# A change to a kernel

A Trainium2 kernel in raw Bass. Each change is traced through the code before it is run; then its result is given, and at the end why.

## The inputs

From the reference program:

~~~python
kernel_name = 'mk_adaln_d1_jaxref_r4_f00bca'
_drawn_inputs = setup_inputs
def setup_inputs(seed: int=0):
    np.random.seed(seed)
    _w = jnp.asarray
    def _L0_attn_setup():
        import jax, jax.numpy as jnp
        import numpy as np
        EPS = 1e-08
        def _combine(c1, c2):
            a1, b1 = c1
            a2, b2 = c2
            return (a1 * a2, a2 * b1 + b2)
        key = jax.random.key(seed)
        ks = jax.random.split(key, 5)
        B, S, D = (4, 512, 256)
        H = 2 * D
        x = jax.random.normal(ks[0], (B, S, D), dtype=jnp.float32)
        rms_scale = jnp.ones((D,), dtype=jnp.float32)
        split_scale = jax.random.uniform(ks[1], (D,), dtype=jnp.float32)
        W_K = jax.random.normal(ks[2], (D, H), dtype=jnp.float32) * D ** (-0.5)
        W_ugg = jax.random.normal(ks[3], (D, 3 * H), dtype=jnp.float32) * D ** (-0.5)
        W_out = jax.random.normal(ks[4], (H, D), dtype=jnp.float32) * H ** (-0.5)
        return {'x': x, 'rms_scale': rms_scale, 'split_scale': split_scale, 'W_K': W_K, 'W_ugg': W_ugg, 'W_out': W_out}
    _L0_attn_in = _L0_attn_setup()
    def _L0_ffn_setup():
        import jax, jax.numpy as jnp
        import numpy as np
        N_EMBED = 256
        FFN_HIDDEN = 1024
        NUM_EXPERTS = 8
        TOP_K = 2
        key = jax.random.key(seed)
        ks = jax.random.split(key, 8)
        d, f, E = (N_EMBED, FFN_HIDDEN, NUM_EXPERTS)
        s_d = 1.0 / np.sqrt(d)
        s_f = 1.0 / np.sqrt(f)
        return {'x': jax.random.normal(ks[0], (2, 512, d), dtype=jnp.float32), 'Wg': jax.random.uniform(ks[1], (d, E), jnp.float32, -s_d, s_d), 'bg': jax.random.uniform(ks[2], (E,), jnp.float32, -s_d, s_d), 'W1': jax.random.uniform(ks[3], (E, d, f), jnp.float32, -s_d, s_d), 'b1': jax.random.uniform(ks[4], (E, f), jnp.float32, -s_d, s_d), 'W2': jax.random.uniform(ks[5], (E, f, d), jnp.float32, -s_f, s_f), 'b2': jax.random.uniform(ks[6], (E, d), jnp.float32, -s_f, s_f)}
    _L0_ffn_in = _L0_ffn_setup()
    _L0_c = _w((lambda *s: np.random.randn(*s).astype(np.float32) * 0.05)(4, 256))
    _L0_wmod = _w((lambda *s: np.random.randn(*s).astype(np.float32) * 0.05)(256, 6 * 256) * 256 ** (-0.5))
    _d = {'L0_attn_x': _L0_attn_in['x'], 'L0_attn_rms_scale': _L0_attn_in['rms_scale'], 'L0_attn_split_scale': _L0_attn_in['split_scale'], 'L0_attn_W_K': _L0_attn_in['W_K'], 'L0_attn_W_ugg': _L0_attn_in['W_ugg'], 'L0_attn_W_out': _L0_attn_in['W_out'], 'L0_ffn_Wg': _L0_ffn_in['Wg'], 'L0_ffn_bg': _L0_ffn_in['bg'], 'L0_ffn_W1': _L0_ffn_in['W1'], 'L0_ffn_b1': _L0_ffn_in['b1'], 'L0_ffn_W2': _L0_ffn_in['W2'], 'L0_ffn_b2': _L0_ffn_in['b2'], 'L0_c': _L0_c, 'L0_wmod': _L0_wmod}
    _x0 = _d['L0_attn_x']
    _d['L0_attn_x'] = jax.random.normal(jax.random.fold_in(jax.random.key(seed), 1), (4, 1024, 256), dtype=_x0.dtype)
    del _x0
    return _d
def setup_inputs(seed=0):
    import zlib
    import numpy as np
    out = dict(_drawn_inputs(seed))
    spreads = {'L0_attn_rms_scale': (1.0, 0.6)}
    factors = {'L0_attn_split_scale': 4.433,
     'L0_attn_W_K': 8.0,
     'L0_ffn_bg': 8.0,
     'L0_ffn_b1': 25.42,
     'L0_ffn_b2': 8.0}
    for name, (base, spread) in spreads.items():
        noise = np.random.default_rng([zlib.crc32(name.encode()), seed]).standard_normal(out[name].shape)
        drawn = base * np.exp(spread * noise) if base else spread * noise
        out[name] = jnp.asarray(drawn.astype(out[name].dtype))
    for name, factor in factors.items():
        out[name] = (out[name] * factor).astype(out[name].dtype)
    return out
~~~

## The kernel

This version passes the check below. Parts that the changes do not touch are left out, as marked.

~~~python
from contextlib import ExitStack
import concourse.bass as bass
from concourse import mybir
F32 = mybir.dt.float32
F32R = mybir.dt.float32r
BF16 = mybir.dt.bfloat16
I32 = mybir.dt.int32
ALU = mybir.AluOpType
ACT = mybir.ActivationFunctionType
AX = mybir.AxisListType.X
D = 256
H = 512
E = 8
# ... lines 14 to 16 left out
TE = 256
# ... lines 18 to 20 left out
NB = 4
TOK = NG * T
CAP = TOK
MAGIC = 0x5F3759DF
NE0, NE = 5, 8
SPARE = E * CAP + E * 256
SENT = 16 * 8
KINDS = (("k_ready", 0), ("in_gated", 2), ("scanned", 1), ("o_gated", 3))
X_LOADED = ("x_loaded0", "x_loaded1", "x_loaded2")
SEMAPHORES = (
    "x_loaded0", "x_loaded1", "x_loaded2", "wk_loaded", "wugg_loaded", "wout_loaded", "wmod_loaded", "wmod2_loaded",
    "vec_loaded", "gate_loaded", "b2_loaded0", "b2_loaded1", "const_made", "iota_made", "vec_turned", "vec_copied", "c_sigmoid",
    "c_silu", "scale_made", "mod_made", "mod0_copied", "mod_copied", "mod_guarded", "mod_written", "mod_loaded0",
    "mod_loaded1", "mod_loaded2", "zero_made", "pads_zeroed", "w_high", "w_low", "wout_gated",
    "x_stats", "x_scaled", "h_ready", "h_squared", "rms_ready", "xn_ready", "xn_turned", "xn_high", "xn_low",
    "hx_ready", "main_done", "in_gated", "k_ready", "out_gated", "u_gated", "w_ready", "scanned",
    "o_gated", "projected", "x2_ready", "x2_stored0", "x2_stored1",
    "x2_summed", "x2_mean", "x2_squared", "x2_stats", "x2_scaled", "x2_scaled_last", "h2_ready", "h2_ready_last", "h2_turned", "h2t_copied", "logits_done",
# ... lines 39 to 45 stand in the diff
def build(nc, x, rms, split, W_K, W_ugg, W_out, Wg, bg, W1, b1, W2, b2, c, wmod, out):
    x_rows = x.rearrange("b s d -> (b s) d")
    out_rows = out.rearrange("b s d -> (b s) d")
    Xd = nc.dram_tensor("disp_x", (SPARE + 128, DW), F32, kind="Internal").ap()
    Xm = Xd.rearrange("r (q c) -> (r q) c", c=MW)
    modd = nc.dram_tensor("mod_rows", (NB, 6 * D), F32, kind="Internal").ap()
    def rows(t, g):
        return t[g * T:(g + 1) * T, :].rearrange("(j p) d -> p j d", p=128)
    with ExitStack() as ctx:
        def sb(stack, name, shape, dt=F32):
            return stack.enter_context(nc.sbuf_tensor(name, shape, dt))
        h2all = sb(ctx, "h2all", [128, 4 * NG, DW])
        wraw0 = sb(ctx, "wraw", [128, 4096])
        mb = sb(ctx, "mb", [128, 3, 6 * D])
        x2b = sb(ctx, "x2b", [128, 2, 4, D])
        ident = sb(ctx, "ident", [128, 128])
        upper = sb(ctx, "upper", [128, 128], BF16)
        ones = sb(ctx, "ones", [128, 128], BF16)
# ... lines 64 to 109 left out
        tp = [ctx.enter_context(nc.psum_tensor(f"tp{i}", [128, 512], F32)) for i in range(2)]
        mm = [ctx.enter_context(nc.psum_tensor(f"mm{i}", [128, 512], F32)) for i in range(4)]
# ... lines 112 to 117 left out
        nom = sb(ctx, "nom", [128, 2])
# ... lines 119 to 137 left out
        fh = sb(ctx, "fh", [128, 2, TE], F32R)
        fl = sb(ctx, "fl", [128, 2, TE], F32R)
        gbr = sb(ctx, "gbr", [128, 2, D])
        with ExitStack() as mixing:
            WH = sb(mixing, "WH", [128, 2, 2048], F32R)
            WL = sb(mixing, "WL", [128, 2, 2048], F32R)
            xh[1] = sb(mixing, "xh1", [128, 2, T], F32R)
            xl[1] = sb(mixing, "xl1", [128, 2, T], F32R)
            xb[1] = sb(mixing, "xb1", [128, 4, D])
            hb[2] = sb(mixing, "hb2", [128, 4, D])
            ob = sb(mixing, "ob", [128, T])
            og = sb(mixing, "og", [128, 2, T])
            sqk = sb(mixing, "sqk", [128, 4, D])
            wog[1] = sb(mixing, "wog1", [128, 4, D])
            hb[3] = sb(mixing, "hb3", [128, 4, D])
            kb = sb(mixing, "kb", [128, 4, T + 1])
            sgi = sb(mixing, "sgi", [128, 2, T])
            cy = sb(mixing, "cy", [128, 4])
        SH[1] = sb(ctx, "SH1", [128, 4096], F32R)
        SL[1] = sb(ctx, "SL1", [128, 4096], F32R)
        hl = sb(ctx, "hl", [128, NF, TE], F32R)
# ... lines 159 to 164 stand in the diff
        mtmp = x2f[0:NB, 6 * D:8 * D].rearrange("p (a d) -> p a d", a=2)
        h2f = h2all[:, :, :].rearrange("p a d -> p (a d)")
        wmod_sb = h2f[:, 0:12 * D].rearrange("p (c n) -> p c n", c=2)
        zfill = h2all[:, 31, :]
        wraw = [wraw0[:, :], h2f[:, 0:4096]]
        wat = wraw[0].rearrange("p (c n) -> p c n", c=2)
        em8 = iof[:, 0:32].rearrange("p (j e) -> p j e", j=4)
        ebase = iof[:, 32:64].rearrange("p (j e) -> p j e", j=4)
        thr = iof[:, 64:176].rearrange("p (e m) -> p e m", e=E)
        tq = iof[:, 176:178]
        nom0 = iof[:, 178:180]
        p32 = iof[:, 196:204].rearrange("p (h i) -> p h i", h=2)
        fills = iof[:, 204:207]
        rowsT = tp[0][:, :].rearrange("p (k t) -> p k t", k=2)
        dump = iof[:, 180:196].rearrange("p (j e) -> p j e", j=2)
        S = {name: ctx.enter_context(nc.semaphore("s_" + name)) for name in SEMAPHORES}
        own = {"dve_a": 0, "dve_b": 0, "dve_c": 0, "act_own": 0, "pool_own": 0}
        def past(e, name, n):
# ... lines 183 to 222 left out
        def split_high(e, n, q):
# ... lines 224 to 226 left out
            done = S["split_high1" if q < 4 else "split_high2"]
            if q < 4 and n >= 2:
                e.tensor_copy(SH[n % 2][:, r], wraw[n % 2][:, r]).then_inc(done, 1)
            else:
                e.activation(SH[n % 2][:, r], wraw[n % 2][:, r], ACT.Copy).then_inc(done, 1)
        def split_low(e, n, q):
            r = slice(q * 512, (q + 1) * 512)
            e.wait_ge(S["split_high1" if q < 4 else "split_high2"], 4 * n + q % 4 + 1)
            e.tensor_tensor(SL[n % 2][:, r], wraw[n % 2][:, r], SH[n % 2][:, r].bitcast(F32), ALU.subtract)\
                .then_inc(S["split_low1" if q < 4 else "split_low2"], 1)
        def split_done(e, n):
            e.wait_ge(S["split_low1"], 4 * (n + 1))
            e.wait_ge(S["split_low2"], 4 * (n + 1))
        def counts_of(e):
            rs = [e.alloc_register(f"counts{h}") for h in range(2)]
            for h in range(2):
                e.reg_load(rs[h], kpk[0:1, h:h + 1])
            return rs
        def count_of(e, rs, n):
            k, half = (e.alloc_register(f"{name}{n}") for name in ("tiles", "half"))
            e.reg_alu(half, rs[n // (E // 2)], 5 * (n % (E // 2)), ALU.logical_shift_right)
            e.reg_alu(k, half, 1, ALU.logical_shift_right)
            e.reg_alu(k, k, 15, ALU.bitwise_and)
            e.reg_alu(half, half, 1, ALU.bitwise_and)
# ... lines 251 to 260 stand in the diff
        def counter(e, engine, names):
            now = dict.fromkeys(names, 0)
            rl = {}
            def grow(name, by):
                if rl:
                    e.reg_add(rl[name], rl[name], by)
                else:
                    now[name] += by
            def due(name, by=0):
                if by:
                    grow(name, by)
                if rl:
                    e.wait_ge(S[name], rl[name])
                    if engine in ("pool", "sp"):
                        e.sem_inc(S["tick_" + engine], 1)
                elif now[name]:
                    e.wait_ge(S[name], now[name])
            def to_registers():
                for name in names:
                    r = e.alloc_register(f"{engine}_{name}")
                    e.reg_mov(r, now[name])
                    rl[name] = r
            return due, grow, to_registers
# ... lines 284 to 287 left out
        def sp_program(e):
            def load_w1(n):
                raw = wraw[n % 2]
                e.dma_start(raw[:, 0:2048].rearrange("p (c n) -> p c n", c=2),
                            W1[n].rearrange("(c p) n -> p c n", p=128)).then_inc(S[f"raw_loaded{n % 2}"], 16)
            def load_w2(n):
                raw = wraw[n % 2]
# ... lines 295 to 320 left out
            for n in range(E):
                e.dma_start(Xd[n * CAP:n * CAP + 128, :], zfill).then_inc(S["pads_zeroed"], 16)
# ... lines 323 to 328 left out
            load_w1(0)
# ... lines 330 to 333 left out
            for g in range(NG):
# ... lines 335 to 340 left out
                if g == NG - 1:
                    e.wait_ge(S["sent0"], 4 * SENT)
                    load_w1(1)
# ... lines 344 to 346 left out
            r_pos, r_at, r_last, r_end, r_spare = (e.alloc_register("sp_" + k) for k in ("pos", "at", "last", "end", "spare"))
            r_late = [e.alloc_register("sp_late0"), e.alloc_register("sp_late1")]
            due, grow, to_registers = counter(e, "sp", ("rows_turned", "meta_copied"))
            def rows_at(n):
                e.reg_alu(r_at, r_pos, r_last, ALU.min)
                e.reg_add(r_at, r_at, n * CAP)
                e.reg_add(r_pos, r_pos, 128)
                return Xd[bass.ds(e.snap(r_at, min_val=0, max_val=E * CAP - 128), 128), :]
            def early_rows():
                e.reg_alu(r_at, r_pos, r_last, ALU.min)
                e.reg_alu(r_at, r_at, r_spare, ALU.max)
                e.reg_add(r_pos, r_pos, 128)
                return Xd[bass.ds(e.snap(r_at, min_val=0, max_val=SPARE), 128), :]
            def load(n):
                for j in range(2):
                    e.dma_start(xin[:, j, :], rows_at(n)).then_inc(S["rows_loaded"], 16)
            def early_load():
                for j in range(2):
                    e.dma_start(xin[:, j, :], early_rows()).then_inc(S["rows_loaded"], 16)
            def bound(q):
                e.reg_load(r_end, boundi[0:1, q:q + 1])
                e.reg_add(r_last, r_end, -128)
                e.reg_alu(r_spare, r_last, 31, ALU.arith_shift_right)
                e.reg_alu(r_spare, r_spare, SPARE, ALU.bitwise_and)
            e.reg_mov(r_pos, 0)
            e.wait_ge(S["first_bound"], 1)
            bound(0)
            e.wait_ge(S["sent0"], 4 * SENT)
            e.wait_ge(S["sent4"], SENT)
            e.wait_ge(S["pads_sent0"], 32)
            e.wait_ge(S["main_done"], 16 * (NG - 1))
            early_load()
            store_x2(NG - 1)
            for i in range(1, NE):
                e.reg_alu(r_pos, r_pos, r_end, ALU.min)
                due("rows_turned", 1)
                due("meta_copied", 1)
                if i == 3:
                    e.wait_ge(S["second_bound"], 1)
                    e.wait_ge(S["sent5"], SENT)
                    bound(1)
                if i == NE0:
                    e.reg_mov(r_late[0], r_pos)
                    bound(2)
                    e.reg_add(r_end, r_end, CAP)
# ... lines 392 to 401 stand in the diff
                    e.wait_ge(S["x2_stored0"], 16 * (NG // 2))
                    e.wait_ge(S["x2_stored1"], 16 * (NG // 2))
                    e.dma_start(b2b[:, 1:E, :].rearrange("p e d -> p (e d)"),
                                b2[1:E, :].rearrange("e d -> (e d)").partition_broadcast(128)).then_inc(S["b2_loaded1"], 16)
            e.reg_alu(r_pos, r_pos, r_end, ALU.min)
            e.reg_add(r_late[1], r_pos, -CAP)
            e.reg_mov(r_pos, r_late[0])
            e.wait_ge(S["counts_ready"], 1)
            e.reg_load(r_last, nmint[0:1, 0:1])
            e.wait_ge(S["sent6"], 2 * SENT)
            e.wait_ge(S["counts_ready"], 2)
            ks = counts_of(e)
            to_registers()
            for n in range(E):
                if n == 1:
                    e.wait_ge(S["pads_done"], 1)
                if n:
                    e.reg_load(r_last, nmint[0:1, n:n + 1])
                    e.reg_mov(r_pos, r_late[1] if n == 1 else 0)
                def tile(first, parts):
# ... lines 422 to 430 stand in the diff
                if n and n + 2 < E:
                    load_w2(n + 2)
            due("rows_turned", 1)
            due("meta_copied", 1)
            for j in range(2):
                e.dma_start(xin[:, j, :], Xd[0:128, :]).then_inc(S["rows_loaded"], 16)
        def pool_program(e):
            e.memset(ident[:, :], 0.0).then_inc(S["const_made"], 1)
            e.memset(upper[:, :], 1.0).then_inc(S["const_made"], 1)
            e.memset(ones[:, :], 1.0).then_inc(S["const_made"], 1)
            e.memset(zcol[:, :], 0.0).then_inc(S["const_made"], 1)
            e.wait_ge(S["const_made"], 4)
            e.affine_select(out=ident[:, :], in_=ident[:, :], compare_op=ALU.not_equal, fill=1.0, base=0,
                            pattern=[[-1, 128]], channel_multiplier=1).then_inc(S["const_made"], 1)
            e.affine_select(out=upper[:, :], in_=upper[:, :], compare_op=ALU.is_gt, fill=0.0, base=0,
                            pattern=[[1, 128]], channel_multiplier=-1).then_inc(S["const_made"], 1)
            e.memset(csum[:, :], 0.0).then_inc(S["const_made"], 1)
            e.memset(zfill, 0.0).then_inc(S["zero_made"], 1)
            e.iota(ioi[:, 0:32].rearrange("p (j e) -> p j e", j=4), [[0, 4], [1, E]], base=-8,
                   channel_multiplier=0).then_inc(S["iota_made"], 1)
            e.iota(ioi[:, 32:64].rearrange("p (j e) -> p j e", j=4), [[0, 4], [CAP, E]], base=0,
                   channel_multiplier=0).then_inc(S["iota_made"], 1)
            e.iota(ioi[:, 64:176].rearrange("p (e m) -> p e m", e=E), [[0, E], [TE, 14]], base=2 * TE,
                   channel_multiplier=0).then_inc(S["iota_made"], 1)
            e.iota(ioi[:, 176:178], [[128, 2]], base=-127, channel_multiplier=1).then_inc(S["iota_made"], 1)
            e.iota(ioi[:, 180:196].rearrange("p (j e) -> p j e", j=2), [[128, 2], [256, E]], base=E * CAP,
                   channel_multiplier=1).then_inc(S["iota_made"], 1)
            for i in range(E // 2):
                e.memset(p32[:, :, i], float(32 ** i)).then_inc(S["iota_made"], 1)
            e.iota(ioi[:, 178:180], [[128, 2]], base=0, channel_multiplier=0).then_inc(S["iota_made"], 1)
            for i in range(3):
                e.memset(iof[:, 204 + i:205 + i], float((i + 1) * TE)).then_inc(S["iota_made"], 1)
            e.memset(bounds[:, 0:1], 0.0).then_inc(S["iota_made"], 1)
            e.memset(bounds[:, 6:7], float(CAP)).then_inc(S["iota_made"], 1)
# ... lines 465 to 520 left out
            def ln2_modulate_half(half):
                g = NG - 1
                b = g // 2
                e.wait_ge(S["x2_scaled_last"], half + 1)
                hv = h2all[:, 4 * g + 2 * half:4 * g + 2 * half + 2, 0:D]
                link(e, e.tensor_tensor(hv, hv, bc(mod(b, 4), 2), ALU.mult), "pool_own")
                e.tensor_tensor(hv, hv, bc(mod(b, 3), 2), ALU.add).then_inc(S["h2_ready_last"], 1)
            def send(g, half):
# ... lines 529 to 533 left out
                for j in range(4 * g + 2 * half, 4 * g + 2 * half + 2):
# ... lines 535 to 565 left out
            due, grow, to_registers = counter(e, "pool", ("y_ready", "meta_copied", "y_sent0", "y_sent1", "gb_loaded"))
# ... lines 567 to 581 left out
            def add_second():
                due("y_sent0", 16)
                add(1)
                grow("y_sent1", 16)
# ... lines 586 to 606 left out
            with e.If_ne(r_few, 0):
# ... lines 608 to 613 left out
            to_registers()
            for n in range(E):
                def tile(first, parts):
                    if first and n + 1 < E:
                        e.wait_ge(S["split_low1"], 4 * (n + 2))
                        e.wait_ge(S["split_low2"], 4 * (n + 1) + 1)
                        for q in range(5, 8):
                            split_low(e, n + 1, q)
                    add_first()
                    if parts == 2:
                        due("y_ready", 1)
                    gather()
                    if parts == 2:
                        add_second()
                    else:
                        grow("y_sent0", 16)
                if n:
                    tile(True, 2)
                more_tiles(e, ks, n, tile)
            due("gb_loaded", 32)
            due("y_sent0")
            due("y_sent1")
        def act_program(e):
            due, grow, to_registers = counter(e, "act", ("layer1_done", "layer2_done", "rows_turned"))
            def weights_high(part, k):
                cols = kinds_of(part)
                e.wait_ge(S[("wk_loaded", "wugg_loaded")[part]], 16)
                e.wait_ge(S["scale_made"], 1)
                e.activation(WH[:, k, cols], wat[:, k, cols], ACT.Copy, scale=sv[:, k:k + 1]).then_inc(S["w_high"], 1)
            def mod_rows(n):
                e.wait_ge(S["mod_made"], n + 3)
                e.activation(modr[:, n * 512:(n + 1) * 512], mm[n][0:NB, :], ACT.Copy).then_inc(S["mod_copied"], 1)
            def ln1_scale(g):
                e.wait_ge(S["x_stats"], g + 1)
                past(e, "x2_ready", g - 3)
                for j in range(4):
                    i = e.activation(hb[g % 4][:, j, :], xb[g % 3][:, j, :], ACT.Identity,
                                     scale=rsn[:, g % 2, 0, j:j + 1], bias=rsn[:, g % 2, 1, j:j + 1])
                i.then_inc(S["x_scaled"], 1)
            def ln1_square(g):
                e.wait_ge(S["h_ready"], g + 1)
                past(e, "rms_ready", g - 1)
                past(e, "h_squared", g)
                for j in range(4):
                    i = e.activation(sqj[:, j, :], hb[g % 4][:, j, :], ACT.Square, accum_out=ss[:, g % 2, j:j + 1])
                i.then_inc(S["h_squared"], 1)
            def ln1_xn(g):
                e.wait_ge(S["rms_ready"], g + 1)
                past(e, "xn_turned", 2 * g)
                for j in range(4):
                    i = e.activation(xnb[:, j, :], hb[g % 4][:, j, :], ACT.Copy, scale=rin[:, g % 2, j:j + 1])
                i.then_inc(S["xn_ready"], 1)
            def xn_high(g):
                for k in range(2):
                    e.wait_ge(S["xn_turned"], 2 * g + k + 1)
                    past(e, "main_done", 16 * (g - 1))
                    e.activation(xh[g % 2][:, k, :], tp[k][:, :], ACT.Copy).then_inc(S["xn_high"], 1)
            def gates_in(g, hc):
# ... lines 672 to 674 left out
                link(e, e.activation(kb[:, hc, 0:1], kb[:, hc, T:T + 1] if g % 2 else zcol[:, :], ACT.Copy), "act_own")
                e.wait_ge(S["main_done"], 4 * n + 1)
                e.activation(kb[:, hc, 1:T + 1], mm[0][:, :], ACT.Sigmoid).then_inc(S["k_ready"], 1)
                e.wait_ge(S["main_done"], 4 * n + 2)
                past(e, "u_gated", n - 1)
                e.activation(sgi[:, n % 2, :], mm[1][:, :], ACT.Sigmoid).then_inc(S["in_gated"], 1)
            def gate_out(g, hc):
                n = 4 * g + hc
                e.wait_ge(S["main_done"], 4 * n + 4)
                e.activation(mm[3][:, :], mm[3][:, :], ACT.Sigmoid).then_inc(S["out_gated"], 1)
# ... lines 685 to 699 left out
            def ln2_scale_half(half):
                g = NG - 1
                e.wait_ge(S["x2_stats"], NG)
                for j in range(2 * half, 2 * half + 2):
# ... lines 704 to 706 left out
                if half:
                    e.sem_inc(S["x2_scaled"], 1)
            def h2t_copy(g):
                past(e, "logits_done", g)
                for k in range(2):
                    e.wait_ge(S["h2_turned"], 2 * g + k + 1)
                    e.activation(h2T[:, k, :], tp[k][:, :], ACT.Copy).then_inc(S["h2t_copied"], 1)
            def h2t_copy_half(g, half):
                past(e, "logits_done", g)
                e.wait_ge(S["h2_turned"], 2 * g + half + 1)
                e.activation(h2T[:, :, half * 256:(half + 1) * 256], tp[1][:, :].rearrange("p (k t) -> p k t", k=2), ACT.Copy)\
                    .then_inc(S["h2t_copied"], 1)
            def gate_sigmoid(g):
                e.wait_ge(S["gate_diff"], g + 1)
                past(e, "weights_ready", g)
                if g < NG - 2:
                    e.activation(sgw[:, :, :], exw[:, :, :], ACT.Sigmoid).then_inc(S["gate_sigmoid"], 1)
                else:
                    e.activation(sgw[:, :, :], exw[:, :, :], ACT.Tanh, scale=0.5).then_inc(S["gate_sigmoid"], 1)
            def high_rows():
                due("rows_turned", 1)
                e.activation(fh[:, :, :], rowsT, ACT.Copy).then_inc(S["rows_high"], 1)
            e.wait_ge(S["const_made"], 4)
            e.activation(gl[:, :], zcol[:, :], ACT.Sigmoid)
            e.wait_ge(S["vec_turned"], 1)
            e.activation(vT[:, :], tp[0][:, 0:76], ACT.Copy).then_inc(S["vec_copied"], 1)
            e.wait_ge(S["vec_copied"], 1)
            e.activation(sgc[:, :], vT[:, 68:76], ACT.Sigmoid).then_inc(S["c_sigmoid"], 1)
            ln1_scale(0)
            weights_high(0, 0)
            weights_high(0, 1)
            mod_rows(0)
            ln1_square(0)
            weights_high(1, 0)
            weights_high(1, 1)
            ln1_xn(0)
            mod_rows(1)
            mod_rows(2)
            xn_high(0)
            for g in range(NG):
                gates_in(g, 0)
                if g >= 2:
                    h2t_copy(g - 2)
# ... lines 750 to 792 left out
            def gelu(n, f, parts):
                c_ = slice(0, 128 * parts)
                due("layer1_done", 1)
                due("layer2_done", 1)
                bias = vT[:, n * NF + f:n * NF + f + 1]
                e.activation(hh[:, f, c_], mm[f % 4][:, c_], ACT.Gelu_apprx_tanh, bias=bias)
                e.activation(mm[f % 4][:, c_], mm[f % 4][:, c_], ACT.Gelu_apprx_tanh, bias=bias)\
# ... lines 800 to 817 left out
                        gate_sigmoid(g - 1)
                    if i == 1 and f == 6:
                        h2t_copy_half(g, 0)
                    if i == 2 and f == 0:
                        h2t_copy_half(g, 1)
                    if i == 3 and f == 0:
                        gate_sigmoid(g)
                    if i == 1 and f in (4, 5):
                        split_high(e, 1, f)
                    if i == 2 and f in (2, 4):
                        split_high(e, 1, 5 + f // 2)
                    if i == 2 and f == 6:
                        split_high(e, 1, 0)
                    if i == 3 and f in (2, 4, 6):
                        split_high(e, 1, f // 2)
                high_rows()
            e.wait_ge(S["counts_ready"], 2)
            ks = counts_of(e)
# ... lines 836 to 841 stand in the diff
                            split_high(e, n + 1, f)
                    high_rows()
                if n:
# ... lines 845 to 851 stand in the diff
                e.wait_ge(S["w_low"], 4)
                if n == 0:
                    e.wait_ge(S["mod_copied"], 3)
                    e.wait_ge(S["mod0_copied"], 2)
                for q in range(2 * part, 2 * part + 2):
                    emptied, kind = KINDS[q]
                    past(e, emptied, n)
                    c0 = kind * H + hc * 128
                    for k in range(2):
                        for t, (a, b) in enumerate(((WH, xh), (WH, xl), (WL, xh))):
                            i = e.matmul(mm[q][:, :], a[:, k, c0:c0 + 128], b[g % 2][:, k, :],
                                         start=(k == 0 and t == 0), stop=(k == 1 and t == 2))
                    i.then_inc(S["main_done"], 1)
            def main(g, hc):
                main_part(g, hc, 0)
                main_part(g, hc, 1)
            def turn_xn(g):
                e.wait_ge(S["xn_ready"], g + 1)
# ... lines 870 to 896 left out
            def turn_h2_half(g, half):
                if g == NG - 1:
                    e.wait_ge(S["h2_ready_last"], half + 1)
# ... lines 900 to 902 left out
                e.wait_ge(S["h2t_copied"], 2 * g + half)
                for k in range(2):
                    for j in range(2):
                        i = e.transpose(tp[1][:, k * 256 + j * 128:k * 256 + (j + 1) * 128],
                                        h2all[:, 4 * g + 2 * half + j, k * 128:(k + 1) * 128], ident[:, :])
# ... lines 908 to 929 left out
                    i = e.matmul(at_base(g), ones[:, :], csum[:, :], start=True, stop=True, skip_group_check=True)
                if g == NG - 1:
                    for j in range(4):
                        e.matmul(at_totals(), ones[:, :], selb[:, j, :], start=(j == 0), stop=False, skip_group_check=True)
                    i = e.matmul(at_totals(), ones[:, :], csum[:, :], start=False, stop=True, skip_group_check=True)
                i.then_inc(S["ranked"], 1)
            def turn():
                due("rows_loaded", 32)
                for k in range(2):
                    for j in range(2):
                        i = e.transpose(rowsT[:, k, j * 128:(j + 1) * 128], xin[:, j, k * 128:(k + 1) * 128], ident[:, :])
                i.then_inc(S["rows_turned"], 1)
            def layer1(n, f):
                w1h, w1l = (t[n % 2][:, 0:2048].rearrange("p (c n) -> p c n", c=2) for t in (SH, SL))
                if f >= 4:
                    due("hidden_low", 1)
                for k in range(2):
                    for t, (a, b) in enumerate(((w1h, fh), (w1h, fl), (w1l, fh))):
# ... lines 948 to 953 stand in the diff
                    due("hidden_low", 1)
                for j in range(parts):
                    for t, (a, b) in enumerate(((hh, w2h), (hh, w2l), (hl, w2h))):
                        i = e.matmul(yb[0][:, j * D:(j + 1) * D], a[:, f, j * 128:(j + 1) * 128], b[:, f, :],
                                     start=(f == 0 and j == 0 and t == 0), stop=(f == NF - 1 and t == 2),
                                     skip_group_check=True)
                i.then_inc(S["layer2_done"], 1)
            e.wait_ge(S["const_made"], 6)
            e.wait_ge(S["vec_loaded"], 64)
            e.transpose(tp[0][:, 0:76], vrow[:, :], ident[0:76, 0:76]).then_inc(S["vec_turned"], 1)
            e.wait_ge(S["c_silu"], 1)
            e.wait_ge(S["wmod_loaded"], 16)
            for to, c0 in ((mm[3], D), (yb[0], 0)):
                for k in range(2):
                    i = e.matmul(to[:, 0:D], scT[:, k, 0:1].to_broadcast([128, 128]), wmod_sb[:, k, c0:c0 + D],
                                 start=(k == 0), stop=(k == 1))
                i.then_inc(S["mod_made"], 1)
            for n in range(3):
                if n == 1:
                    e.wait_ge(S["wmod2_loaded"], 16)
                for k in range(2):
                    i = e.matmul(mm[n][0:NB, :], scT[:, k, :], wmod_sb[:, k, n * 512:(n + 1) * 512],
# ... lines 976 to 1005 left out
            e.sem_inc(S["layer2_done"], NF)
            e.wait_ge(S["split_low1"], 4)
            for i in range(NE):
                n = early(i)
                if i == NE0:
                    split_done(e, 1)
                due("rows_low", 1)
                for f in range(NF):
# ... lines 1014 to 1016 left out
                    layer1(n, f)
# ... lines 1018 to 1022 left out
                    if i == 0 and f == 4:
                        e.wait_ge(S["split_low2"], 4)
# ... lines 1025 to 1029 left out
                    if i == 2 and f == 0:
                        turn_h2_half(g, 1)
                    if i == 2 and f == 2:
                        logits(g)
                    if i == 3 and f == 0:
                        rank(g)
                    if f >= 4:
                        if f == 4 and i:
                            due("y_taken", 1)
                        layer2(n, f - 4, 2)
                layer2(n, NF - 4, 2)
                turn()
                for f in range(NF - 3, NF):
                    layer2(n, f, 2)
            e.wait_ge(S["counts_ready"], 2)
            ks = counts_of(e)
            to_registers()
            for n in range(E):
                if n:
# ... lines 1049 to 1057 stand in the diff
                            layer2(n, f - lag, parts)
                    layer2(n, NF - lag, parts)
                    turn()
                    for f in range(NF - lag + 1, NF):
                        layer2(n, f, parts)
                if n:
                    tile(True, 2)
                more_tiles(e, ks, n, tile)
        def dve_program(e):
            due, grow, to_registers = counter(e, "dve", ("gelu_done", "rows_high", "layer2_done", "y_taken", "y_sent0", "y_sent1",
                                                         "rows_loaded", "gb_loaded", "dve_d"))
            def rsqrt(v, y, a):
                yield from lk(e, e.tensor_scalar(a.bitcast(I32), v.bitcast(I32), 1, None, ALU.logical_shift_right), "dve_a")
                yield from lk(e, e.tensor_scalar(y.bitcast(I32), a.bitcast(I32), -1, MAGIC, ALU.mult, ALU.add), "dve_a")
                for _ in range(3):
                    yield from lk(e, e.tensor_tensor(a, y, y, ALU.mult), "dve_a")
                    yield from lk(e, e.scalar_tensor_tensor(a, a, -0.5, v, ALU.mult, ALU.mult), "dve_a")
                    yield from lk(e, e.scalar_tensor_tensor(y, a, 1.5, y, ALU.add, ALU.mult), "dve_a")
            def moments(src, q, y, free, free_n, ready):
# ... lines 1077 to 1123 left out
            def low_rows():
                due("rows_high", 1)
                e.tensor_tensor(fl[:, :, :], rowsT, fh[:, :, :].bitcast(F32), ALU.subtract).then_inc(S["rows_low"], 1)
            def columns():
                due("rows_loaded", 32)
                e.tensor_reduce(xm[:, :, :], xin[:, :, D:DW].unsqueeze(3), AX, ALU.max).then_inc(S["meta_copied"], 1)
            def recur(g, hc):
# ... lines 1131 to 1133 left out
                e.tensor_tensor(mm[2][:, :], mm[2][:, :], sgi[:, n % 2, :], ALU.mult).then_inc(S["u_gated"], 1)
                e.wait_ge(S["k_ready"], n + 1)
                e.wait_ge(S["u_gated"], n + 1)
                e.scalar_tensor_tensor(mm[2][:, :], kb[:, hc, 1:T + 1], 1.0, mm[2][:, :], ALU.subtract, ALU.mult)\
                    .then_inc(S["w_ready"], 1)
                e.wait_ge(S["w_ready"], n + 1)
                e.tensor_tensor_scan(ob[:, :], kb[:, hc, 0:T], mm[2][:, :], cy[:, hc:hc + 1] if g % 2 else 0.0,
# ... lines 1141 to 1144 left out
                e.tensor_tensor(og[:, n % 2, :], ob[:, :], mm[3][:, :], ALU.mult).then_inc(S["o_gated"], 1)
# ... lines 1146 to 1169 left out
            def top2(g):
# ... lines 1171 to 1175 left out
                def first(src, mx, to):
# ... lines 1177 to 1183 left out
                yield from first(Lg[:, :, :], m1, sel1)
                yield from lk(e, e.scalar_tensor_tensor(rt[:, 1, :, :], sel1, -3e38, Lg[:, :, :], ALU.mult, ALU.add), "dve_b")
                yield from lk(e, e.tensor_reduce(m2, rt[:, 1, :, :], AX, ALU.max), "dve_b")
                yield from first(rt[:, 1, :, :], m2, sel2)
# ... lines 1188 to 1209 left out
            def place(g):
# ... lines 1211 to 1228 left out
                if g == NG - 2:
# ... lines 1230 to 1233 left out
                    e.tensor_scalar(bounds[:, 7:10], fills, base[:, 1, 1:2], float(CAP), ALU.min, ALU.add)
# ... lines 1235 to 1248 left out
            def pads_go(n0, n1):
# ... lines 1250 to 1254 left out
                e.tensor_scalar(prei[:, :, n0:n1], t, float(DW // MW), float(D // MW), ALU.mult, ALU.add)\
# ... lines 1256 to 1276 left out
            def tile_counts():
                e.tensor_scalar(less[:, 0:1], bounds[:, 5:6], float(TE), None, ALU.subtract)
                yield
                yield from lk(e, e.tensor_scalar(less[:, 1:2], bounds[:, 9:10], float(CAP), None, ALU.subtract), "dve_a")
# ... lines 1281 to 1291 left out
            e.tensor_scalar(mb[:, 0, D:2 * D], mm[3][:, 0:D], 1.0, None, ALU.add).then_inc(S["mod0_copied"], 1)
# ... lines 1293 to 1341 left out
            def hidden(f, parts):
                w_ = slice(0, 128 * parts)
                due("gelu_done", 1)
                e.tensor_tensor(hl[:, f, w_], mm[f % 4][:, w_], hh[:, f, w_].bitcast(F32), ALU.subtract)\
                    .then_inc(S["hidden_low"], 1)
            def row_weights(f, end, following):
                if f in range(1, 6):
                    due("dve_d", 1)
                if f == 0:
                    mark(e.tensor_tensor(a, at, nom[:, :].unsqueeze(2).to_broadcast([128, 2, 2]), ALU.is_ge))
                if f == 1:
                    mark(e.scalar_tensor_tensor(b, at, end, a, ALU.is_lt, ALU.mult))
                if f == 2:
                    mark(e.tensor_tensor(c_, b, xm[:, :, 0:2], ALU.mult))
                if f == 3:
                    mark(e.tensor_reduce(wB[:, :], c_, AX, ALU.add))
                if f == 4:
                    mark(following())
                if f == 5:
                    mark(e.tensor_reduce(tokn[:, :], xm[:, :, 4].bitcast(I32).unsqueeze(2), AX, ALU.max))
            def result(b2row, parts, fresh):
                due("layer2_done", NF)
                e.tensor_tensor(ytmp[:, 0:parts, :], yb[0][:, 0:parts * D].rearrange("p (j d) -> p j d", j=parts),
                                bc(b2row, parts), ALU.add).then_inc(S["y_taken"], 1)
                due("y_taken", 1)
                for j in range(parts):
# ... lines 1368 to 1374 left out
            grow("layer2_done", NF)
            mark(e.tensor_tensor(nom[:, :], nom0, bounds[:, 0:1].to_broadcast([128, 2]), ALU.add))
# ... lines 1377 to 1382 left out
            for i in range(NE):
# ... lines 1384 to 1387 left out
                for f in range(NF):
                    hidden(f, 2)
                    row_weights(f, bounds[:, q:q + 1], lambda: e.tensor_tensor(
                        nom[:, :], nom0, bounds[:, following:following + 1].to_broadcast([128, 2]), ALU.add))
# ... lines 1392 to 1422 left out
                low_rows()
                due("gb_loaded", 32)
                columns()
                if i == 0:
                    weave(choice)
                    some(4, spread)
                if i == 2:
                    weave(second)
                result(b2b[:, 1, :] if early(i) else b2e[:, :], 2, i == 0)
            ks = counts_of(e)
            to_registers()
            for n in range(E):
                if n == 1:
                    mark(e.tensor_tensor(nom[:, :], nom0, bounds[:, 9:10].to_broadcast([128, 2]), ALU.add))
                    due("dve_d", 1)
                elif n:
                    mark(e.tensor_scalar(nom[:, :], nom0, float(n * CAP), None, ALU.add))
                    due("dve_d", 1)
# ... lines 1441 to 1447 stand in the diff
                            if f in range(1, 6):
                                split_low(e, n + 1, f - 1)
                    due("dve_d", 1)
                    low_rows()
                    due("gb_loaded", 32)
                    columns()
                    result(b2b[:, n, :] if n else b2e[:, :], parts, False)
                if n:
                    tile(True, 2)
                more_tiles(e, ks, n, tile)
        block = ctx.enter_context(nc.Block())
        @block.sync
        def _(e):
            sp_program(e)
        @block.gpsimd
        def _(e):
            pool_program(e)
        @block.scalar
# ... lines 1466 to 1489 left out
~~~

## The check

Each version is built for the chip and then run in the instruction-level simulator with its race detector on. The run must end, and the outputs must be finite and agree with the reference within bounds. A version can fail by a data race, a semaphore race, a deadlock, NaN or inf, wrong values, a read of memory that it has not written, or a refusal by the build. The simulator fills memory that was never written with NaN and refuses most reads of bytes that still belong to an earlier tile. The race detector takes semaphore waits and drains, with what follows from them, as order. Queue order serves between TensorE's matmuls and transposes, except in the row-tile case below; on another engine it does not order a compute instruction's write after an earlier compute instruction's read, whatever the distance. It also counts as data races, when nothing orders them, two engines on one PSUM bank and 32-partition quadrant, reads included; two matmuls from different row tiles of one tiling mode into one bank and quadrant; and two Pool instructions in which different Q7 cores both read or both write the same 16 partitions, the cores being counted from each operand's start partition. A wait on an engine's compute instruction covers its earlier compute instructions. Most reads of SBUF or PSUM bytes last written under another tensor's name are refused, padding included.

## Change 1, to the kernel above

~~~diff
--- before.py
+++ after.py
@@ -39,7 +39,7 @@
     "chosen", "ranked", "ranks_read", "places_ready", "sent0", "sent4", "sent5", "sent6", "counted", "first_bound", "second_bound",
     "total_counted", "counts_ready", "gate_diff", "gate_sigmoid", "weights_ready", "pad_places", "pads_sent0",
     "pads_sent1", "few_ready", "pads_done", "meta_made", "meta_copied", "gb_loaded", "tick_pool", "tick_sp",
-    "raw_loaded0", "raw_loaded1", "split_high1", "split_high2", "split_low1", "split_low2", "rows_loaded",
+    "rows_raw", "raw_loaded0", "raw_loaded1", "split_high1", "split_high2", "split_low1", "split_low2", "rows_loaded",
     "rows_turned", "rows_high", "rows_low", "layer1_done", "gelu_done", "hidden_low", "layer2_done", "y_taken",
     "y_ready", "y_sent0", "y_sent1", "dve_a", "dve_b", "dve_c", "dve_d", "act_own", "pool_own",
 )
@@ -159,6 +159,7 @@
         hh = sb(ctx, "hh", [128, NF, TE], F32R)
         ysb = sb(ctx, "ysb", [128, 2, D])
         ytmp = sb(ctx, "ytmp", [128, 2, D])
+        fr = sb(ctx, "fr", [128, 2, 128])
         x2f = x2b[:, :, :, :].rearrange("p a j d -> p (a j d)")
         b2b = x2f.rearrange("p (e d) -> p e d", e=E)
         modr = x2f[0:NB, 0:6 * D]
@@ -251,10 +252,10 @@
             return e.snap(k, min_val=1, max_val=CAP // TE - 1), half
         def more_tiles(e, rs, n, tile):
             k, half = count_of(e, rs, n)
+            with e.If_ne(half, 0):
+                tile(False, 1)
             with e.Fori(0, k):
                 tile(False, 2)
-            with e.If_ne(half, 0):
-                tile(False, 1)
         def tiles(e, rs, n, tile):
             tile(True, 2)
             more_tiles(e, rs, n, tile)
@@ -392,10 +393,8 @@
                     e.reg_add(r_last, r_last, CAP)
                     e.reg_mov(r_pos, CAP)
                 early_load()
-                if i == 2:
+                if i == 3:
                     split_done(e, 0)
-                    load_w1(2)
-                if i == 3:
                     load_w2(2)
                 if i == 4:
                     e.wait_ge(S["x2_scaled"], NG)
@@ -422,9 +421,11 @@
                     due("rows_turned", 1)
                     due("meta_copied", 1)
                     load(n)
-                    if first and n + 2 < E:
-                        split_done(e, n)
-                        load_w1(n + 2)
+                    if parts == 1:
+                        e.reg_add(r_pos, r_pos, -128)
+                    if first and n + 1 < E:
+                        split_done(e, n - 1)
+                        load_w1(n + 1)
                 if n:
                     tile(True, 2)
                 more_tiles(e, ks, n, tile)
@@ -836,6 +837,8 @@
             to_registers()
             for n in range(E):
                 def tile(first, parts):
+                    if parts == 1:
+                        e.activation(fr[:, :, :], rowsT[:, :, 0:128], ACT.Copy).then_inc(S["rows_raw"], 1)
                     for f in range(NF):
                         gelu(n, f, parts)
                         if first and n + 1 < E and f >= 4:
@@ -845,7 +848,7 @@
                     tile(True, 2)
                 more_tiles(e, ks, n, tile)
         def pe_program(e):
-            due, grow, to_registers = counter(e, "pe", ("hidden_low", "y_taken", "rows_loaded", "rows_low"))
+            due, grow, to_registers = counter(e, "pe", ("hidden_low", "y_taken", "rows_loaded", "rows_low", "rows_raw"))
             def main_part(g, hc, part):
                 n = 4 * g + hc
                 e.wait_ge(S["xn_low"], 2 * g + 2)
@@ -948,6 +951,13 @@
                         i = e.matmul(mm[f % 4][:, 0:TE], a[:, k, f * 128:(f + 1) * 128], b[:, k, :],
                                      start=(k == 0 and t == 0), stop=(k == 1 and t == 2))
                 i.then_inc(S["layer1_done"], 1)
+            def layer1_half(n, f):
+                w1 = wraw[n % 2][:, 0:2048].rearrange("p (c n) -> p c n", c=2)
+                if f >= 4:
+                    due("hidden_low", 1)
+                for k in range(2):
+                    i = e.matmul(mm[f % 4][:, 0:128], w1[:, k, f * 128:(f + 1) * 128], fr[:, k, :], start=(k == 0), stop=(k == 1))
+                i.then_inc(S["layer1_done"], 1)
             def layer2(n, f, parts):
                 w2h, w2l = (t[n % 2][:, 2048:4096].rearrange("p (c n) -> p c n", c=NF) for t in (SH, SL))
                 if f >= 4:
@@ -1049,9 +1059,14 @@
                     split_done(e, n)
                 def tile(first, parts):
                     due("rows_low", 1)
+                    if parts == 1:
+                        due("rows_raw", 1)
                     lag = 4 if parts == 2 else 6
                     for f in range(NF):
-                        layer1(n, f)
+                        if parts == 2:
+                            layer1(n, f)
+                        else:
+                            layer1_half(n, f)
                         if f == lag:
                             due("y_taken", 1)
                         if f >= lag:
@@ -1441,7 +1456,7 @@
                 def tile(first, parts):
                     for f in range(NF):
                         hidden(f, parts)
-                        row_weights(f, float((n + 1) * CAP), lambda: e.tensor_scalar(nom[:, :], nom[:, :], float(TE), None, ALU.add))
+                        row_weights(f, float((n + 1) * CAP), lambda: e.tensor_scalar(nom[:, :], nom[:, :], float(128 * parts), None, ALU.add))
                         if first and n + 1 < E:
                             if f < 4:
                                 split_high(e, n + 1, f)
~~~

### Trace

1. The hunks in order.
- `SEMAPHORES` gains `rows_raw`.
- New SBUF tensor `fr` [128, 2, 128] F32, 1024 bytes per partition.
- `more_tiles` runs the half tile (`parts == 1`) before the `Fori` of full tiles, on all five engines.
- SP early loop: `load_w1(2)` goes; `split_done(e, 0)` moves from i == 2 to i == 3, before `load_w2(2)`.
- SP `tile`: `r_pos` steps back 128 in a half tile; the first tile does `split_done(e, n - 1)` and `load_w1(n + 1)` into `wraw[(n + 1) % 2][:, 0:2048]`, semaphore `raw_loaded{(n+1)%2}`.
- ACT `tile`: a half tile starts with a copy `rowsT[:, :, 0:128]` (PSUM `tp[0]`) to `fr`, incrementing `rows_raw`.
- PE counter gains `rows_raw`.
- New `layer1_half`: F32 matmuls from `wraw[n % 2]` and `fr` into `mm[f % 4][:, 0:128]`.
- PE `tile`: a half tile waits for `rows_raw` and calls `layer1_half`.
- DVE: `nom` advances by `128 * parts`.

2. Accesses to `tp[0]` at a tile boundary. PE `turn()` writes `rowsT` and increments `rows_turned`. ACT ends a tile with `high_rows()`: `due("rows_turned", 1)`, then `e.activation(fh[:, :, :], rowsT, ACT.Copy).then_inc(S["rows_high"], 1)`. DVE `low_rows()` does `due("rows_high", 1)`, then `e.tensor_tensor(fl[:, :, :], rowsT, fh[:, :, :].bitcast(F32), ALU.subtract).then_inc(S["rows_low"], 1)`. In the passing code ACT and DVE take turns on `tp[0]` through `rows_high`. After `high_rows()` ACT does not touch `tp[0]` again until the next `rows_turned`.

3. The new ACT copy, run for an expert with `half != 0`. For n = 1, tile t is `tile(True, 2)` and tile t+1 is `tile(False, 1)`.
- ACT: `high_rows()` of tile t, which raises `rows_high` to R+1. The very next ACT instruction inside `If_ne(half, 0)` is the copy to `fr`, with no `due` before it.
- DVE: once `rows_high` reaches R+1, it reads all of `rowsT` in `low_rows()` of tile t.
- `rowsT` is `tp[0][:, :]`, 512 fp32 per partition, one whole bank over all four quadrants. The copy reads columns 0:128 and 256:384 of it.

Is the ACT read ordered against the DVE read? From DVE to ACT it would need a wait that covers `low_rows()`, such as one on `rows_low`. ACT's counter holds only `("layer1_done", "layer2_done", "rows_turned")`, and nothing stands between `high_rows()` and the copy. From ACT to DVE it would need a wait on `rows_raw`. DVE's counter lacks it, and `rows_high` is incremented by the instruction before the copy, so that wait does not cover the copy. The Trainium skill, "PSUM — Partial Sum Buffer", states that a ScalarE read and a VectorE read on one bank and quadrant collide, whether or not the columns coincide. The check counts this pair as a data race, reads included. Both reads are released by the same `rows_high` increment, and no edge joins them.

4. The same for n = 0. There is no first tile, so the half tile now follows the early loop directly. ACT's last early `high_rows()` is followed by `wait_ge(S["counts_ready"], 2)` and `counts_of(e)`. The lines that raise `counts_ready` are left out. DVE's `low_rows()` for i = 7 is the reader in question, and the counts are needed by SP and Pool independently of it. No printed line places that increment after this `low_rows()`. For n ≥ 1 the gap of step 3 is fully printed, so the finding does not rest on this case.

5. Does a half tile run? `half` is bit `5 * (n % 4)` of the packed count, set from the routing. Its computation is left out. With 4096 tokens and two experts each, 8192 rows spread over eight experts, and each expert has its own bit. With eight data-dependent bits, all zero for n = 1..7 is improbable, so the branch is expected to run at least once.

6. Other orders around `fr` and `tp[0]`.
- PE write of `tp[0]` before the copy: `due("rows_turned", 1)` in the preceding `high_rows()` closes it.
- Next `turn()` after the copy: PE passes `due("rows_raw", 1)` at the start of the half tile, before its `turn()`.
- Rewrite of `fr` in a later expert: ACT has by then passed `due("layer1_done", 1)` for all f of the earlier half tile, which covers PE's reads.
- `rows_raw` counts agree: one increment and one `grow` per half tile, under the same `half` bit on ACT and PE.

7. `layer1_half` reading `wraw[n % 2][:, 0:2048]`. Who overwrites it? It is `load_w1(n + 2)`, now issued in SP's first tile of expert n+1, after `due("rows_turned", 1)`.
- SP's first early load waits for no turn, and each later tile call waits for one more turn. The turn that a call waits for is printed inside a PE tile, after that tile's `layer1` loop.
- SP's call m waits for the turn that consumed the rows loaded by call m−1. Those rows belong to PE's next tile, so SP runs one tile ahead.
- SP's call for tile t therefore waits for the turn inside PE tile t−1, and the half tile precedes at least one full tile (`min_val=1` on k).
- PE's half-tile matmuls of expert n come before that turn on TensorE, so the load follows them.
- For n = 1, `load_w1(2)` replaces `wraw[0]` after expert 0's tiles in the same way.

This hazard closes through `rows_turned`. The read of `wraw` by PE follows `split_done(e, n)`, which follows the DMA through the split chain.

8. `raw_loaded` counts. W1(2) now arrives after W2(2), reversing the earlier order on `raw_loaded0`. The wait values inside `split_high` are left out. If q < 4 waits for the first 16 of expert n, W2's completion could meet it; that cannot be decided from the printed lines. `load_w2(n + 2)` after `more_tiles` keeps W2 ahead of W1 for later experts too. It stays a possible second fault.

9. Row positions. SP loads one tile ahead, so the step back of 128 in the half-tile call shifts the rows loaded by the following call, which matches a half tile consuming 128 rows only if the call and the tile it feeds line up. DVE's `nom` advance is made in the same tile index. A mismatch would give wrong values, which are judged only after the run ends.

10. Build. `fr` adds 1 KiB; the total cannot be formed from the printed lines. `layer1_half` has F32 for both operands, SBUF inputs and a PSUM output of 128 columns with `start` on k == 0. `wraw[1]` is a view of `h2all`, written by DMA under that name. The ACT copy reads PSUM and writes SBUF fp32, both permitted to ScalarE.

11. Weighing. The unordered ACT and DVE reads of `tp[0]` in step 3 arise on every schedule once a half tile follows another tile, and nothing printed closes them. The `raw_loaded0` order of step 8 is only possible, as are a space refusal and a value error. The forecast is a data race, a PSUM bank conflict between the copy to `fr` and `low_rows()`.

Verdict before the run: it fails with a data race (chance of passing: 7 in 100).

### Result

The version failed with a data race.

~~~text
PsumBankConflict: PSUM bank conflict (core 0): Activation READ(tp0) and the earlier DVE READ(tp0) both use PSUM bank 0, partitions 0-31, and nothing orders them: the earlier instruction is DVE instruction #1072 and engine Activation is only synchronized with DVE instructions through #1066.
Prior Instruction I-12243 : DVE TensorTensor wait:S[s_rows_high]>=9 out=[dt.float32r@fl_set:[[512, 128], [1, 512]]] in=[dt.float32@tp0_set:[[512, 128], [1, 512]], dt.float32@fh_set:[[512, 128], [1, 512]]] op=AluOpType.subtract  update:S[s_rows_low]++1
Current Instruction I-3638 : ACT Activation out=[dt.float32@fr_set:[[256, 128], [1, 256]]] in=[dt.float32@tp0_set:[[512, 128], [256, 2], [1, 128]], 0, 1, 0] func=ActivationFunctionType.Copy  update:S[s_rows_raw]++1
~~~

## Trying a fix

Step 3 found it. DVE #1072 is `low_rows()` behind `s_rows_high>=9`; I-3638 is the ACT copy to `fr`, synchronized only through #1066. Nine is one turn before the early loop plus `NE`: step 4's n = 0 case. Also, `load_w2(n + 2)` lost its earlier `split_done(e, n)`, so that wait returns.

~~~diff
--- before.py
+++ after.py
@@ -431,4 +431,5 @@
                 more_tiles(e, ks, n, tile)
                 if n and n + 2 < E:
+                    split_done(e, n)
                     load_w2(n + 2)
             due("rows_turned", 1)
@@ -636,5 +637,5 @@
             due("y_sent1")
         def act_program(e):
-            due, grow, to_registers = counter(e, "act", ("layer1_done", "layer2_done", "rows_turned"))
+            due, grow, to_registers = counter(e, "act", ("layer1_done", "layer2_done", "rows_turned", "rows_low"))
             def weights_high(part, k):
                 cols = kinds_of(part)
@@ -728,4 +729,5 @@
                 due("rows_turned", 1)
                 e.activation(fh[:, :, :], rowsT, ACT.Copy).then_inc(S["rows_high"], 1)
+                grow("rows_low", 1)
             e.wait_ge(S["const_made"], 4)
             e.activation(gl[:, :], zcol[:, :], ACT.Sigmoid)
@@ -839,4 +841,5 @@
                 def tile(first, parts):
                     if parts == 1:
+                        due("rows_low")
                         e.activation(fr[:, :, :], rowsT[:, :, 0:128], ACT.Copy).then_inc(S["rows_raw"], 1)
                     for f in range(NF):
~~~

Each `high_rows()` grows ACT's `rows_low` count, so `due("rows_low")` puts the copy after DVE's read. DVE's next increment needs a later `rows_high`, so the count cannot overrun and no cycle arises. The restored `split_done(e, n)` waits for splits made one expert earlier. Risks are one more ACT register, an initial turn likely made through `high_rows()`, and the left-out `raw_loaded` counts of step 8. A pass is more likely than not. Chance of passing: 72 in 100.

The patched version passed the check.

The run confirms that ordering the copy after `low_rows()` closes the conflict; the patched version was not run on a chip. `due("rows_low")` cures the fault and gives up only the overlap of those two reads. A copy ahead of the `fh` copy in `high_rows()` would be another place. "Nine is one turn before the early loop plus `NE`" rests on left-out lines. The `split_done(e, n)` hunk was not tested alone.

## Why change 1 failed

The rule comes from the message and agrees with the Trainium skill, "PSUM — Partial Sum Buffer": two engines on one bank and quadrant collide, reads included. In the passing kernel ACT read `tp[0]` again only after `due("rows_turned", 1)`, which PE raises after its own `due("rows_low", 1)`.

A chip would be harmed if the reads overlap: that page reports an error status and wrong data for colliding readers (not run).

The trace in hindsight. Step 3 decided it, naming both reads. If the 9 is read rightly, the message settles step 4's doubt, which rested on left-out lines: `counts_ready` does not cover that `low_rows()`. It also settles step 5's guess and step 10's space doubt.

Steps 2 and 6 hold. Step 3 is false in "Both reads are released by the same `rows_high` increment": only DVE's read waits for it, and the copy merely follows `high_rows()` in ACT's own order.

Step 7 is false in "SP's call for tile t therefore waits for the turn inside PE tile t−1". SP's call at i = 1 waits for the first turn, which comes before PE's tile i = 0, so a call for tile t waits for the turn inside PE tile t−2. The conclusion for `load_w1(n + 2)` survives: at least one full tile follows the half tile, so tile t−2 is the half tile or a later one, and a tile's turn follows its layer 1 matmuls.

Step 8's load order and step 9's row positions stand unchanged in the patched version, which passed. No step of the trace asked whether `load_w2(n + 2)` still follows the splits of expert n once `split_done(e, n)` has left the first tile. The patched version puts that wait back before the load; it has no part in the reported conflict.

To carry over. When a change adds an access, even a read, to a PSUM bank and quadrant that another engine also accesses, find the chain of waits that orders the two. A wait on a TensorE write orders two readers only if that write was itself ordered after the other read, as in the passing kernel. An increment on the instruction before the new read does not cover it.
